# A change to a kernel

A Trainium2 kernel in raw Bass. Each change is traced through the code before it is run; then its result is given, and at the end why.

## The inputs

From the reference program:

~~~python
kernel_name = 'mk_adaln_d2_jaxref_r8_0a8568'
~~~

The reference program's inputs, by name, type and shape:

~~~text
L0_attn_x: float32 [8, 512, 128]
L0_attn_ddlerp_w: float32 [128, 128]
L0_attn_mix_r: float32 [128]
L0_attn_mix_k: float32 [128]
L0_attn_mix_v: float32 [128]
L0_attn_mix_g: float32 [128]
L0_attn_mix_w: float32 [128]
L0_attn_r_w: float32 [128, 128]
L0_attn_k_w: float32 [128, 128]
L0_attn_v_w: float32 [128, 128]
L0_attn_g_w: float32 [128, 128]
L0_attn_w_w: float32 [128, 128]
L0_attn_out_w: float32 [128, 128]
L0_attn_gn_weight: float32 [128]
L0_attn_gn_bias: float32 [128]
L0_ffn_ln_scale: float32 [128]
L0_ffn_ln_bias: float32 [128]
L0_ffn_gate_w: float32 [8, 128]
L0_ffn_Wg: float32 [8, 128, 256]
L0_ffn_Wu: float32 [8, 128, 256]
L0_ffn_Wd: float32 [8, 256, 128]
L0_ffn_sWg: float32 [128, 256]
L0_ffn_sWu: float32 [128, 256]
L0_ffn_sWd: float32 [256, 128]
L0_c: float32 [8, 128]
L0_wmod: float32 [128, 768]
L1_attn_pos_emb: float32 [1024, 128]
L1_attn_global_memory: float32 [1, 64, 128]
L1_attn_conv_w: float32 [128, 128, 4]
L1_attn_conv_b: float32 [128]
L1_attn_gate_w: float32 [256, 128]
L1_attn_gate_b: float32 [128]
L1_attn_out_w: float32 [128, 128]
L1_attn_out_b: float32 [128]
L1_ffn_Wgate: float32 [128, 8]
L1_ffn_bgate: float32 [8]
L1_ffn_W1: float32 [8, 128, 256]
L1_ffn_b1: float32 [8, 256]
L1_ffn_W2: float32 [8, 128, 256]
L1_ffn_b2: float32 [8, 256]
L1_ffn_Wg: float32 [8, 256, 256]
L1_ffn_bg: float32 [8, 256]
L1_ffn_Wl: float32 [8, 256, 256]
L1_ffn_bl: float32 [8, 256]
L1_ffn_W3: float32 [8, 256, 128]
L1_ffn_b3: float32 [8, 128]
L1_c: float32 [8, 128]
L1_wmod: float32 [128, 768]
~~~

## The kernel

This version passes the check below. Parts that the changes do not touch are left out, as marked.

~~~python
from contextlib import ExitStack
import concourse.bass as bass
from concourse import mybir
F32 = mybir.dt.float32
I32 = mybir.dt.int32
U32 = mybir.dt.uint32
ALU = mybir.AluOpType
ACT = mybir.ActivationFunctionType
AX = mybir.AxisListType.X
P = 128
NB, T = 8, 512
NT = T // P
H, DH = 16, 8
E, F = 8, 256
FC = F // P
WIN = 64
G = 64
HG = 4
NHG = H // HG
CAP = NB * T + P
MAXB = 2 * NB * T // P + E
YPAD = 2 * NB * T
ROW = P + 2
HB = 4
PASSES = MAXB // (2 * HB)
L1 = PASSES * 2 * HB
LN_EPS, GN_EPS, ROUTE_EPS = 1e-5, 0.00064, 1e-5
DECAY = 0.5 * 0.6065306597126334
RSQRT_MAGIC = 0x5F3759DF
(V_MIXR, V_MIXK, V_MIXV, V_MIXG, V_MIXW, V_GNW, V_GNB, V_LNS, V_LNB, V_CONVB, V_GATEB, V_B1) = range(12)
NV = V_B1
C_ID, C_CEN, C_AVG, C_ONE, C_TRI, C_HEAD, C_IOTA = 0, P, 2 * P, 3 * P, 4 * P, 5 * P, 5 * P + H
C_BASE = C_IOTA + E
C_DST = C_BASE + E
C_BLK = C_DST + 2 * NT
NC = C_BLK + MAXB
W_DD, W_R, W_K, W_V, W_G, W_W, W_O = range(7)
M_GA, M_SB, M_CB, M_GB = range(4)
def build(nc, io):
    nc.disable_value_cache = True
    with ExitStack() as ctx:
        def sb(name, shape, dt=F32):
            return ctx.enter_context(nc.sbuf_tensor(name, shape, dt))
        def sem(name):
            return ctx.enter_context(nc.semaphore(name))
        bank = [ctx.enter_context(nc.psum_tensor(f"bank{i}", [P, 512], F32)) for i in range(8)]
# ... lines 47 to 80 left out
        X = x[:, :, :]
# ... lines 82 to 94 left out
        lgT = [rows[:, 3:5, :], w0d_rows[:, 0:2, :]]
        oT = w0d_rows[:, 2, :]
        xhf = w0d_rows[:, 3, :].rearrange("p (t d) -> p t d", t=NT)
        h2T1 = rows[:, 8, :]
# ... lines 99 to 104 left out
        region = sb("region", [P, H, T])
# ... lines 106 to 126 left out
        bT = rows[:, 8:10, :].rearrange("p a (c n) -> p (a c) n", c=2)
        bO = rows[:, 10:12, :].rearrange("p a (c n) -> p (a c) n", c=2)
        bG = region[:, 0:2, :].rearrange("p a (c n) -> p (a c) n", c=2)
        bYs = tuple(r.rearrange("p h (k d) -> p h k d", k=HB) for r in (region[:, 2:4, :], hh[:, :, :]))
# ... lines 131 to 170 left out
        M_NAMES = "ld00 ld01 ld10 ld11 sc00 sc01 sc10 sc11 tin xT up s z tz zT dn s2 g o to oT out yb y".split()
# ... lines 172 to 174 left out
            def __missing__(self, name):
                assert name in names, name
                self[name] = sem(name)
                return self[name]
        S = Semaphores()
        R_STEPS = (19, 18)
        ROUTE_BANK = (6, 2)
        block = ctx.enter_context(nc.Block())
        def bc(ap, n, axis):
            ap = ap.unsqueeze(axis)
            shape = list(ap.shape)
            shape[axis] = n
            return ap.to_broadcast(shape)
# ... lines 188 to 204 left out
        SCAT = 2 * NT * 16
        TAB_STEPS, Q_STEPS, MOD_STEPS = 17, 12, 6
        SCALE = float(DH) ** -0.5
        NU = NT * 2 * NHG
# ... lines 209 to 212 left out
        def score_bank(u):
            return (0, 1, 7)[u % NU % 3]
        def steps(b, u):
            return b * total_steps + STEP_OF[u] if u >= 0 else (b - 1) * total_steps + STEP_OF[u + NU]
# ... lines 217 to 224 left out
        def passes(eng, l, body):
            with eng.Fori(0, PASSES // 2) as i:
                body(i * 2 + l * PASSES, i, 0, False)
                body(i * 2 + (l * PASSES + 1), i, 1, False)
            body((l + 1) * PASSES - 1, PASSES // 2, 0, True)
        def experts_of(engine, l, g):
            n = (g - l * PASSES) * 2 * HB
            ap = tab[0:1, 1, n:n + 2 * HB] if isinstance(n, int) else tab[0:1, 1, bass.ds(n, 2 * HB)]
            return nc.values_load_multi_w_load_instructions(ap, engines=[engine], min_val=0, max_val=E - 1,
                                                             skip_runtime_bounds_check_because="the table's second row is the expert's number cut at E - 1")[1]
        def uses(l, i, p):
            return i + l * ((PASSES + 1) // 2 - p)
        def blk(ap, l, g, h, k):
            n = (g - l * PASSES) * 2 * HB + h * HB + k
            return ap[:, n:n + 1] if isinstance(n, int) else ap[:, bass.ds(n, 1)]
        TICKS = 2 * DH
# ... lines 241 to 251 left out
        def settled(eng):
            eng.sem_inc(S["settled"], 1)
        def pad_rows(eng, engine, e0):
            rows_ = nc.values_load_multi_w_load_instructions(padrow[0:1, e0:e0 + E // 2], engines=[engine], min_val=0,
                                                             max_val=(E - 1) * CAP + NB * T)[1]
            for e in range(e0, e0 + E // 2):
                eng.dma_start(io["slots"][bass.ds(rows_[e - e0], P), :], io["padrows"][e * P:(e + 1) * P, :]).then_inc(S["pad"], 16)
# ... lines 259 to 268 left out
            def load_mods(l, b):
                sp.dma_start(mrow[:, :, :].rearrange("p k d -> p (k d)"),
                             io["mods"][l, bass.ds(b, 1), :].squeeze(0).partition_broadcast(P)).then_inc(S["load_m"], 16)
# ... lines 272 to 283 left out
                def load_next(g, i, p):
                    for h in range(2):
                        sp.wait_ge(S[f"m_sc{p}{h}"], uses(l, i, p) * 16 * HB)
                        settled(sp)
                        load_half(g, p, h)
# ... lines 289 to 297 left out
            def all_scattered(l):
                for p in range(2):
                    for h in range(2):
                        sp.wait_ge(S[f"m_sc{p}{h}"], uses(l + 1, 0, p) * 16 * HB)
            def one(ap, b):
                return ap[b:b + 1] if isinstance(b, int) else ap[bass.ds(b, 1)]
            def load_a(b):
                sp.dma_start(xa, one(xsrc, b).squeeze(0)).then_inc(S["load_a"], 16)
            def front(b, p):
                pass
# ... lines 308 to 334 left out
            def load_front(b):
                sp.dma_start(xf, one(xres, b).squeeze(0)).then_inc(S["load_f"], 16)
                sp.dma_start(yin, one(yres, b).squeeze(0)).then_inc(S["load_f"], 16)
                sp.dma_start(mgb, one(io["mods"][0, :, M_GB * P:(M_GB + 1) * P], b).squeeze(0).partition_broadcast(P)).then_inc(S["load_f"], 16)
            def store_front(b):
                sp.wait_ge(S["c_x0"], b * 3 + 3)
                settled(sp)
                sp.dma_start(one(xres, b).squeeze(0), xf).then_inc(S["st_xf"], 16)
                sp.wait_ge(S["st_xf"], b * 16 + 16)
                settled(sp)
            def front(b, p):
                load_front(b)
                store_front(b)
# ... lines 348 to 378 left out
        def _(v):
            V = nc.vector
# ... lines 381 to 391 left out
                def link(ins, wait=True):
                    n[0] += 1
                    ins.then_inc(s, 1)
                    if wait:
                        v.wait_ge(s, b * R_STEPS[layer] + n[0])
# ... lines 397 to 433 left out
                def link(ins):
                    n[0] += 1
                    ins.then_inc(s, 1)
                    v.wait_ge(s, (b + layer * NB) * Q_STEPS + n[0])
# ... lines 438 to 452 left out
            def start_counts():
                V.tensor_copy(base[:, 0, :], consts[:, C_BASE:C_BASE + E]).then_inc(S["prep_q"], 1)
                V.tensor_copy(dcur[:, :, :].rearrange("p k t -> p (k t)"), consts[:, C_DST:C_DST + 2 * NT]).then_inc(S["prep_q"], 1)
# ... lines 456 to 458 left out
                def link(ins):
                    n[0] += 1
                    ins.then_inc(s, 1)
                    v.wait_ge(s, layer * TAB_STEPS + n[0])
# ... lines 463 to 483 left out
            def experts(l):
                def m(x):
                    return S["m_" + x]
# ... lines 487 to 497 left out
                def second(h):
                    v.wait_ge(S["load_bias"], 32)
                    for k in range(HB + 1):
                        n = g * 2 * HB + h * HB + k
                        if k < HB:
                            v.wait_ge(m("dn"), n - L1 + 1)
                            V.tensor_tensor(bS[:, k, :], bank[k][:, :], bgl[:, bass.ds(ex_of[h][k], 1), :].squeeze(1), ALU.add).then_inc(m("s2"), 1)
                        if k:
                            v.wait_ge(m("g"), n)
                            V.tensor_tensor(bO[:, k - 1, :], bG[:, k - 1, :], bS[:, k - 1, F:2 * F], ALU.mult).then_inc(m("o"), 1)
                def last(h):
                    for k in range(HB):
                        n = g * 2 * HB + h * HB + k
                        v.wait_ge(m("out"), g * 2 * HB + (h + 1) * HB)
                        V.tensor_tensor(bYb[:, k, :], bank[7][:, k * P:(k + 1) * P], b3[:, bass.ds(ex_of[h][k], 1), :].squeeze(1), ALU.add).then_inc(m("yb"), 1)
# ... lines 513 to 533 left out
                passes(v, l, body)
            def add_experts(b, sem_, X, gate, yin=yin):
                y = yin[:, :, 0, :]
                V.tensor_tensor(y, y, yin[:, :, 1, :], ALU.add).then_inc(S[sem_], 1)
                v.wait_ge(S[sem_], 3 * b + 1)
                V.tensor_tensor(y, y, bc(gate, NT, 1), ALU.mult).then_inc(S[sem_], 1)
                v.wait_ge(S[sem_], 3 * b + 2)
                V.tensor_tensor(X, X, y, ALU.add).then_inc(S[sem_], 1)
                v.wait_ge(S[sem_], 3 * b + 3)
# ... lines 543 to 582 left out
            def stats_first(b):
                v.wait_ge(S["load_a"], 16 * b + 16)
                ln_stats(xa, "ln1_st", b, statsf, mvf)
            hs, h = hT[:, 0:T], hT[:, 1:T + 1]
            def shift(b):
                v.wait_ge(S["a_hT"], b + 1)
                V.tensor_tensor(dT, h, hs, ALU.subtract).then_inc(S["a_d"], 1)
# ... lines 590 to 599 left out
            def lerp_rv(b, p):
                v.wait_ge(S["a_B"], b + 1)
                V.scalar_tensor_tensor(out=xvs[p], in0=bT_, scalar=vecs[:, V_MIXV:V_MIXV + 1], in1=aT_,
                                       op0=ALU.mult, op1=ALU.add).then_inc(S["a_xv"], 1)
                V.scalar_tensor_tensor(out=xrs[p], in0=bT_, scalar=vecs[:, V_MIXR:V_MIXR + 1], in1=aT_,
                                       op0=ALU.mult, op1=ALU.add).then_inc(S["a_xr"], 1)
            def gate(b, p):
                v.wait_ge(S["a_tg"], b + 1)
                V.scalar_tensor_tensor(out=gss[p], in0=tg, scalar=1.0, in1=bank[2][:, :], op0=ALU.add,
                                       op1=ALU.mult).then_inc(S["a_gs"], 1)
            def keyed(b, p, j):
                v.wait_ge(S["a_vrep"], b * DH + j + 1)
                V.tensor_tensor(kv[:, j % 2, :], kSs[p], bank[3][:, :], ALU.mult).then_inc(S["a_kv"], 1)
            def scan(b, p, j, first):
                v.wait_ge(S["a_kv"], b * DH + j + 1)
                if j >= 2 or not first:
                    v.wait_ge(S["a_pr"], b * DH + j - 1)
                V.tensor_tensor_scan(out=st[:, j % 2, :], data0=decs[p], data1=kv[:, j % 2, :], initial=0.0,
                                     op0=ALU.mult, op1=ALU.add).then_inc(S["a_scan"], 1)
            def head_norm(b, part):
                n = [8 * part]
                def link(ins):
                    n[0] += 1
                    ins.then_inc(S["a_gn"], 1)
                    v.wait_ge(S["a_gn"], b * 16 + n[0])
# ... lines 625 to 640 left out
            def residual(b):
                v.wait_ge(S["load_b0"], 32 * b + 32)
                v.wait_ge(S["a_proj"], b + 1)
                V.tensor_tensor(Xf, Xf, bank[6][:, :], ALU.add).then_inc(S["a_x"], 1)
                v.wait_ge(S["a_x"], b + 1)
                ln_stats(X, "ln2_st", b)
# ... lines 647 to 654 left out
            def shared_product(b, c):
                v.wait_ge(S["b_su"], b * FC + c + 1)
                V.tensor_tensor(a_sb[:, c, :], s_sb[:, c, :], bank[(1, 5)[c]][:, :], ALU.mult).then_inc(S["b_a"], 1)
            def add_shared(b):
                v.wait_ge(S["load_d"], 32 * b + 32)
                v.wait_ge(S["b_y"], b + 1)
                V.tensor_tensor(acc, bank[6][:, :].rearrange("p (t d) -> p t d", t=NT), bc(mgd, NT, 1),
                                ALU.mult).then_inc(S["b_x"], 1)
                v.wait_ge(S["b_x"], 2 * b + 1)
                V.tensor_tensor(xd, xd, acc, ALU.add).then_inc(S["b_x"], 1)
            def front(b, p):
                stats_first(b)
                shift(b)
                lerp(b)
                lerp_rv(b, p)
                gate(b, p)
            def step(i, p, units, prev, nxt, prev2):
                a, b, c, q = i + 1, i - 1, i - 2, 1 - p
                for t in range(TICKS):
# ... lines 674 to 681 left out
                    if nxt:
# ... lines 683 to 690 left out
                        if t == 14:
                            gate(a, q)
                    if prev2:
                        if t == 1:
# ... lines 695 to 717 left out
            def add_front(b, p):
                v.wait_ge(S["load_f"], 48 * b + 48)
                add_experts(b, "c_x0", xf, mgb)
            def stats_front(b, p):
                ln_stats(xf, "ln1_st", b + NB, statsf, mvf)
            def positions(b, p):
                v.wait_ge(S["c_hT"], b + 1)
                V.tensor_tensor(xTs[p], xTs[p], posT[:, :], ALU.add).then_inc(S["c_xT"], 1)
            def global_keys(b, p, hg):
                hs = slice(hg * HG, (hg + 1) * HG)
                v.wait_ge(S["c_comp"], b + 1)
                V.tensor_tensor(gm[p][:, hs, :], bc(gtT[:, :], HG, 1), bc(headmask[:, hs], 2 * G, 2), ALU.mult).then_inc(S["c_gm"], 1)
# ... lines 730 to 759 left out
            def mix(b, p):
# ... lines 761 to 764 left out
                v.wait_ge(S["c_mix"], b + 1)
                V.scalar_tensor_tensor(out=oT, in0=eT, scalar=0.5, in1=lgT[p][:, 0, :], op0=ALU.mult,
                                       op1=ALU.add).then_inc(S["c_oT"], 1)
            def residual(b, p):
                v.wait_ge(S["load_k"], 32 * b + 32)
                v.wait_ge(S["c_proj"], b + 1)
                V.tensor_tensor(Xf, Xf, bank[2][:, :], ALU.add).then_inc(S["c_x"], 1)
                v.wait_ge(S["c_x"], b + 1)
                ln_stats(X, "ln2_st", b + NB)
            def modulate(b, p):
                v.wait_ge(S["c_xh2"], 4 * b + 4)
                v.wait_ge(S["pay_free"], NB + b + 1)
                V.tensor_tensor(h2, xh[:, :, :], bc(mrow[:, M_CB, :], NT, 1), ALU.mult).then_inc(S["c_h2"], 1)
                v.wait_ge(S["c_h2"], 2 * b + 1)
                V.tensor_tensor(h2, h2, bc(mrow[:, M_SB, :], NT, 1), ALU.add).then_inc(S["c_h2"], 1)
            def front(b, p):
                add_front(b, p)
                stats_front(b, p)
                positions(b, p)
                for hg in range(NHG):
                    global_keys(b, p, hg)
# ... lines 786 to 831 left out
        def _(p):
            G_ = nc.gpsimd
# ... lines 834 to 840 left out
            def normalise(s_xh, b, xh=xh, x=x, mv=mv, rstd=rstd):
                for t in range(NT):
                    if t == 0:
                        settled(p)
                    G_.tensor_scalar(xh[:, t, :], x[:, t, :], mv[:, t, 0:1], rstd[:, t:t + 1], ALU.subtract,
                                     ALU.mult).then_inc(S[s_xh], 1)
# ... lines 847 to 856 left out
            def scattered(l, b):
                p.wait_ge(S["scattered"], (b + l * NB) * SCAT + SCAT)
                p.sem_inc(S["pay_free"], 1)
# ... lines 860 to 870 left out
            def norm_first(b):
                ln_scale("ln1_st", "ln1_rs", b, vepsf, mvf, rstdf)
                normalise("a_xh1", b, xha, xa, mvf, rstdf)
            def decay(b, p_):
                p.wait_ge(S["a_tz"], b + 1)
                settled(p)
                G_.tensor_scalar(decs[p_], decs[p_], 1.0, DECAY, ALU.add, ALU.mult).then_inc(S["a_dec"], 1)
            def received(b, j, first):
                p.wait_ge(S["a_scan"], b * DH + j + 1)
                p.wait_ge(S["a_rS"], b * DH + j + 1)
                if j >= 2 or not first:
                    p.wait_ge(S["a_acc"], b * DH + j - 1)
                G_.tensor_tensor(pr[:, j % 2, :], st[:, j % 2, :], rS[:, j % 2, :], ALU.mult).then_inc(S["a_pr"], 1)
            def front(b, p_):
                norm_first(b)
                decay(b, p_)
# ... lines 887 to 914 left out
            def norm_front(b, q):
                ln_scale("ln1_st", "ln1_rs", b + NB, vepsf, mvf, rstdf)
                normalise("c_xh1", b, xhf, xf, mvf, rstdf)
            def local_keys(b, q, half):
                p.wait_ge(S["c_xT"], b + 1)
                settled(p)
                for h in range(H):
                    G_.tensor_scalar(xm[half][:, h, :], xTs[q][:, half * 2 * P:(half + 1) * 2 * P], headmask[:, h:h + 1], None,
                                     ALU.mult).then_inc(S["c_xm"], 1)
            def gated_out(b):
                p.wait_ge(S["load_k"], 32 * b + 32)
                G_.tensor_tensor(owg[:, :], wo1[:, :], mrow[:, M_GA, :], ALU.mult).then_inc(S["c_owg"], 1)
                G_.tensor_tensor(obg[:, :], outb[:, :], mrow[0:1, M_GA, :], ALU.mult).then_inc(S["c_owg"], 1)
            def difference(b, q):
                p.wait_ge(S["c_nev"], b * NT + NT)
                G_.tensor_tensor(dT, lgT[q][:, 1, :], lgT[q][:, 0, :], ALU.subtract).then_inc(S["c_dl"], 1)
            def front(b, q):
                norm_front(b, q)
                local_keys(b, q, 0)
# ... lines 934 to 939 left out
                        p.wait_ge(S["c_S"], i * NU)
                    local_keys(i, q, 1)
                if prev:
                    gated_out(b)
                    difference(b, q_)
                if nxt:
                    p.wait_ge(S["c_S"], i * NU + NU // 2)
                    local_keys(i + 1, q_, 0)
                if prev:
                    ln_scale("ln2_st", "ln2_rs", b + NB)
                    normalise("c_xh2", b)
                    scatter(1, b, 0)
                    scatter(1, b, 1)
                    scattered(1, b)
            attention_rows(p, front, step)
            results(1)
        @block.scalar
        def _(a):
            A = nc.scalar
            a.wait_ge(S["load_w"], 16 * len(loads))
            for l in range(2):
                A.activation(siluc[:, l, :], cT[:, l, :], ACT.Silu).then_inc(S["silu_c"], 1)
            a.wait_ge(S["small_ev"], 4)
            a.wait_ge(S["prep_v"], 30)
            def vec(i):
                return vecs[:, i:i + 1]
            def col(l, k, b):
                return modT[:, l, k, b:b + 1] if isinstance(b, int) else modT[:, l, k, bass.ds(b, 1)]
            def second_copy(l, b):
                a.wait_ge(S["a_h2" if l == 0 else "c_h2"], 2 * b + 2)
                A.activation(pay[:, 1, :, 0:P], h2, ACT.Copy).then_inc(S["copied"], 1)
            def modulate_first(b):
                a.wait_ge(S["a_tr"], b + 1)
                A.activation(hT[:, 1:T + 1], bank[0][:, :], ACT.Identity, scale=col(0, 1, b), bias=col(0, 0, b)).then_inc(S["a_hT"], 1)
            def decide(b):
                a.wait_ge(S["a_dd"], b + 1)
                A.activation(tT, bank[1][:, :], ACT.Tanh).then_inc(S["a_t1"], 1)
                a.wait_ge(S["a_t1"], b + 1)
                A.activation(tT, tT, ACT.Tanh, scale=0.5).then_inc(S["a_t2"], 1)
            def key(b, p):
                a.wait_ge(S["a_k"], b + 1)
                A.activation(kSs[p], bank[0][:, :], ACT.Copy).then_inc(S["a_kS"], 1)
            def decay(b, p):
                a.wait_ge(S["a_z"], b + 1)
                A.activation(decs[p], bank[1][:, :], ACT.Tanh, scale=0.5).then_inc(S["a_tz"], 1)
            def gate_tanh(b):
                a.wait_ge(S["a_g"], b + 1)
                A.activation(tg, bank[2][:, :], ACT.Tanh, scale=0.5).then_inc(S["a_tg"], 1)
            def reception(b, j, first):
                a.wait_ge(S["a_rrep"], b * DH + j + 1)
                if j >= 2 or not first:
                    a.wait_ge(S["a_pr"], b * DH + j - 1)
                A.activation(rS[:, j % 2, :], bank[4][:, :], ACT.Copy).then_inc(S["a_rS"], 1)
            def squares(b):
                a.wait_ge(S["a_acc"], (b + 1) * DH)
                A.activation(accS, bank[7][:, :], ACT.Copy).then_inc(S["a_sq"], 1)
                A.activation(sq, bank[7][:, :], ACT.Square).then_inc(S["a_sq"], 1)
            def front(b, p):
                modulate_first(b)
                decide(b)
                key(b, p)
                decay(b, p)
                gate_tanh(b)
            def step(i, p, units, prev, nxt, prev2):
                n, b, c, q = i + 1, i - 1, i - 2, 1 - p
                for t in range(TICKS):
                    if prev and t == 0:
                        squares(b)
                    if units and t % 2 == 0:
                        reception(i, t // 2, not prev)
                    if nxt:
                        if t == 5:
                            modulate_first(n)
                        if t == 7:
                            decide(n)
                        if t == 10:
                            key(n, q)
                        if t == 11:
                            decay(n, q)
                        if t == 13:
                            gate_tanh(n)
                    if prev2:
                        if t == 1:
                            a.wait_ge(S["r_sorted"], c + 1)
                            A.activation(ex[:, :, :], ex[:, :, :], ACT.Exp).then_inc(S["r_exp"], 1)
                            for k in range(FC):
                                a.wait_ge(S["b_uv"], c * FC + k + 1)
                                A.activation(s_sb[:, k, :], bank[(0, 2)[k]][:, :], ACT.Silu).then_inc(S["b_su"], 1)
                    if prev:
                        if t == 7:
                            a.wait_ge(S["a_onT"], b + 1)
                            A.activation(y1, bank[5][:, :], ACT.Identity, scale=gnv[:, 0:1], bias=gnv[:, 1:2]).then_inc(S["a_y1"], 1)
                        if t == 14:
                            second_copy(0, b)
                            a.wait_ge(S["a_h2p"], b + 1)
                            A.activation(h2T, bank[5][:, :], ACT.Copy).then_inc(S["a_h2T"], 1)
            recurrent_rows(a, front, step)
            def experts(l):
                def m(x):
                    return S["m_" + x]
                def num(h, k):
                    return g * 2 * HB + h * HB + k
                def inputs_T(h):
                    a.wait_ge(m("tin"), 2 * g + h + 1)
                    A.activation(bxT[:, h % 2, :], bank[4][:, :], ACT.Copy).then_inc(m("xT"), 1)
                def turned(h, k, s_in, s_out):
                    a.wait_ge(m(s_in), num(h, k) + 1 - (L1 if s_in == "to" else 0))
                    A.activation(bT[:, k, :], bank[5 + k % 2][:, 0:2 * P], ACT.Copy).then_inc(m(s_out), 1)
                def gate(h, k):
                    if l == 0:
                        a.wait_ge(m("up"), num(h, k) + 1)
                        A.activation(bG[:, k, :], bank[k][:, 0:F], ACT.Silu).then_inc(m("g"), 1)
                    else:
                        a.wait_ge(m("s2"), num(h, k) - L1 + 1)
                        A.activation(bG[:, k, :], bS[:, k, 0:F], ACT.Silu).then_inc(m("g"), 1)
                def weigh(h, k):
                    if l == 0:
                        a.wait_ge(m("out"), num(h, HB - 1) + 1)
                    else:
                        a.wait_ge(m("yb"), num(h, k) - L1 + 2)
                    src = bank[7][:, k * P:(k + 1) * P] if l == 0 else bYb[:, k, :]
                    A.activation(bY[:, h, k, :], src, ACT.Copy, scale=xin[:, h, k, P:P + 1]).then_inc(m("y"), 1)
                if l == 0:
                    a.sem_inc(m("y"), 1)
                def gates(*hk):
                    for h, k in hk:
                        gate(h, k)
                def weighs(h):
                    for k in range(HB):
                        weigh(h, k)
                def z_T(*hk):
                    for h, k in hk:
                        turned(h, k, "tz", "zT")
                def body(g_, i_, p, last):
                    nonlocal g, xin, bY
                    g, xin, bY = g_, xins[p], bYs[p]
                    if l == 0:
                        gates((0, 0), (0, 1), (0, 2), (0, 3))
                        inputs_T(1)
                        z_T((0, 0), (0, 1), (0, 2))
                        gate(1, 0)
                        z_T((0, 3))
                        gates((1, 1), (1, 2))
                        weighs(0)
                        gate(1, 3)
                        if not last:
                            inputs_T(2)
                        z_T((1, 0), (1, 1), (1, 2), (1, 3))
                        weighs(1)
                    else:
                        def end(h):
                            for k in range(HB):
                                turned(h, k, "to", "oT")
                        inputs_T(1)
                        z_T((0, 0), (0, 1))
                        gate(0, 0)
                        z_T((0, 2))
                        gate(0, 1)
                        z_T((0, 3))
                        gates((0, 2), (0, 3))
                        end(0)
                        z_T((1, 0), (1, 1))
                        gate(1, 0)
                        z_T((1, 2))
                        weigh(0, 0)
                        gate(1, 1)
                        z_T((1, 3))
                        weigh(0, 1)
                        gate(1, 2)
                        weigh(0, 2)
                        gate(1, 3)
                        weigh(0, 3)
                        if not last:
                            inputs_T(2)
                        end(1)
                        weighs(1)
                a.wait_ge(S["m_tab"], (l + 1) * TAB_STEPS)
                pad_rows(a, mybir.EngineType.Activation, E // 2)
                g, xin, bY = l * PASSES, None, None
                inputs_T(0)
                passes(a, l, body)
            experts(0)
            def modulate_front(b, p):
                a.wait_ge(S["c_tr"], b + 1)
                A.activation(xTs[p], bank[2][:, :], ACT.Identity, scale=col(1, 1, b), bias=col(1, 0, b)).then_inc(S["c_hT"], 1)
            def compressed(b):
                a.wait_ge(S["c_conv"], b + 1)
                A.activation(gtT[:, 0:G], bank[2][:, 0:G], ACT.Identity, bias=vec(V_CONVB)).then_inc(S["c_comp"], 1)
            def local_values(b, p):
                a.wait_ge(S["c_va_t"], b + 1)
                A.activation(vaug[p][:, :, :, 0:DH].rearrange("p t h c -> p (t h) c"),
                             bank[2][:, :].rearrange("p (a c) -> p a c", c=DH), ACT.Copy).then_inc(S["c_va"], 1)
            def global_values(b, p):
                a.wait_ge(S["c_gaug_t"], b + 1)
                A.activation(gaug[p][:, :, 0:DH], bank[2][:, 0:P].rearrange("p (h c) -> p h c", c=DH), ACT.Copy).then_inc(S["c_gaug"], 1)
            def exps(b, u):
                src = (u // NHG) % 2
                parts = [(0, P, 0, P)] if src == 0 else [(0, WIN, 0, WIN), (WIN, P, WIN, P)]
                a.wait_ge(S["c_sub"], steps(b, u))
                for (p0, p1, k0, k1) in parts:
                    e_ = eS[src][p0:p1, u % 2, :, k0:k1]
                    A.activation(e_, e_, ACT.Exp, scale=SCALE).then_inc(S["c_exp"], 1)
            def evac(b, u, first):
                a.wait_ge(S["c_tr2"], b * NU + u + 1)
                if u >= 2 or not first:
                    a.wait_ge(S["c_pv"], b * NU + u - 1)
                A.activation(eT2[:, u % 2, :, :], bank[3 + u % 2][:, :].rearrange("p (h k) -> p h k", h=HG),
                             ACT.Copy).then_inc(S["c_ev"], 1)
            def mixed_T(b, p, t):
                a.wait_ge(S["c_ntr"], b * NT + t + 1)
                A.activation(lgT[p][:, :, t * P:(t + 1) * P], bank[5 + t % 2][:, 0:2 * P].rearrange("p (s k) -> p s k", s=2),
                             ACT.Copy).then_inc(S["c_nev"], 1)
            def gate_tanh(b):
                a.wait_ge(S["c_gate"], b + 1)
                A.activation(tT, bank[2][:, :], ACT.Tanh, scale=0.5, bias=gnv[:, 2:3]).then_inc(S["c_tm"], 1)
            def front(b, p):
                modulate_front(b, p)
                compressed(b)
                local_values(b, p)
                global_values(b, p)
            def step(i, p, units, prev, nxt):
                b, q = i - 1, 1 - p
                for u in range(NU):
                    if units:
                        exps(i, u)
                        if u >= 2:
                            evac(i, u - 2, not prev)
                    if u < 2 and prev:
                        evac(b, NU + u - 2, False)
                    if u % (2 * NHG) == 6 and units and u > 6:
                        mixed_T(i, p, u // (2 * NHG) - 1)
                    if u == 6 and prev:
                        mixed_T(b, q, NT - 1)
                    if nxt:
                        if u == 8:
                            modulate_front(i + 1, q)
                        if u == 13:
                            compressed(i + 1)
                        if u == 15:
                            local_values(i + 1, q)
                        if u == 17:
                            global_values(i + 1, q)
                    if prev:
                        if u == 18:
                            gate_tanh(b)
                        if u == 27:
                            second_copy(1, b)
                        if u == 28:
                            a.wait_ge(S["c_h2p"], b + 1)
                            A.activation(h2T1, bank[2][:, :], ACT.Copy).then_inc(S["c_h2T"], 1)
                        if u == 30:
                            a.wait_ge(S["r_sorted"], b + NB + 1)
                            A.activation(ex[:, :, :], ex[:, :, :], ACT.Exp).then_inc(S["r_exp"], 1)
            attention_rows(a, front, step)
            experts(1)
        @block.tensor
        def _(t_):
            M = nc.tensor.matmul
            def tile(i):
                return slice(i * P, (i + 1) * P)
            def transposes(out_bank, src):
                for t in range(NT):
                    ins = nc.tensor.transpose(out_bank[:, tile(t)], src[:, t, :], ident)
                return ins
            def project(out, src, layer):
                for t in range(NT):
                    ins = M(out[:, tile(t)], src[:, tile(t)], owg[:, :], start=True, stop=layer == 0)
                    if layer == 1:
                        ins = M(out[:, tile(t)], ones1[:, :], obg[:, :], start=False, stop=True)
                return ins
            def logits(layer, h2T=h2T):
                for t in range(NT):
                    ins = M(bank[ROUTE_BANK[layer]][:, t * E:(t + 1) * E], h2T[:, tile(t)], gatec[:, layer, :], start=True, stop=True)
                return ins
            def rank(l, b):
                t_.wait_ge(S["q_m"], b + l * NB + 1)
                ms = msum[:, :, :].rearrange("p t e -> p (t e)")
                M(bank[ROUTE_BANK[l]][:, 64:64 + NT * E], consts[:, C_TRI:C_TRI + P], ms, start=True, stop=True)
                M(bank[ROUTE_BANK[l]][:, 128:128 + NT * E], consts[:, C_ONE:C_ONE + P], ms, start=True, stop=True).then_inc(S["q_p"], 1)
            t_.wait_ge(S["load_w"], 16 * len(loads))
            t_.wait_ge(S["prep_v"], 30)
            t_.wait_ge(S["silu_c"], 2)
            M(bank[7][:, 0:E], avg, gatetmp[:, :], start=True, stop=True)
            M(bank[7][:, E:2 * E], lnb_bc, gate0[:, :], start=True, stop=True)
            for l in range(2):
                for k, chunk in enumerate((0, 1, 3, 4)):
                    o = 64 + (l * 4 + k) * NB
                    ins = M(bank[7][:, o:o + NB], wmod[:, l, tile(chunk)], siluc[:, l, :], start=True, stop=True)
            ins.then_inc(S["small_mm"], 1)
            for l in range(2):
                M(bank[l][0:NB, 0:3 * P], siluc[:, l, :], wmod[:, l, 2 * P:5 * P], start=True, stop=True)
                M(bank[l][0:NB, 3 * P:4 * P], siluc[:, l, :], wmod[:, l, 5 * P:6 * P], start=True, stop=True).then_inc(S["mod_mm"], 1)
            t_.wait_ge(S["mod_done"], MOD_STEPS)
            t_.wait_ge(S["small_ev"], 4)
            def first_T(b):
                t_.wait_ge(S["a_xh1"], 4 * b + 4)
                transposes(bank[0], xha).then_inc(S["a_tr"], 1)
            def decide(b):
                t_.wait_ge(S["a_hT"], b + 1)
                M(bank[1][:, :], wa0[:, W_DD, :], hT[:, 0:T], start=True, stop=True).then_inc(S["a_dd"], 1)
            def mixed(b, out, w, i, s):
                t_.wait_ge(S["a_B"], b + 1)
                M(out[:, :], wa0[:, w, :], aT_, start=True, stop=False)
                M(out[:, :], wmix[:, i, :], bT_, start=False, stop=True).then_inc(S[s], 1)
            def key(b):
                mixed(b, bank[0], W_K, 0, "a_k")
            def decay(b):
                mixed(b, bank[1], W_W, 2, "a_z")
            def gate(b):
                mixed(b, bank[2], W_G, 1, "a_g")
            def repeated(b, p, j, first):
                if j == 0:
                    t_.wait_ge(S["a_xr"], b + 1)
                if j or not first:
                    t_.wait_ge(S["a_kv"], b * DH + j)
                M(bank[3][:, :], wrep[:, 1, j, :], xvs[p], start=True, stop=True).then_inc(S["a_vrep"], 1)
                if j or not first:
                    t_.wait_ge(S["a_rS"], b * DH + j)
                M(bank[4][:, :], wrep[:, 0, j, :], xrs[p], start=True, stop=True).then_inc(S["a_rrep"], 1)
            def accumulate(b, j, first):
                if j == 0 and not first:
                    t_.wait_ge(S["a_sq"], 2 * b)
                t_.wait_ge(S["a_pr"], b * DH + j + 1)
                for t in range(NT):
                    ins = M(bank[7][:, tile(t)], pr[:, j % 2, tile(t)], center, start=(j == 0 and t == 0),
                            stop=(j == DH - 1 and t == NT - 1), skip_group_check=True)
                ins.then_inc(S["a_acc"], 1)
            def front(b, p):
                first_T(b)
                decide(b)
                key(b)
                decay(b)
                gate(b)
            def up(b, c):
                M(bank[(0, 2)[c]][:, :], wsh[:, tile(c)], h2T, start=True, stop=True)
                M(bank[(1, 5)[c]][:, :], wsh[:, F + c * P:F + (c + 1) * P], h2T, start=True, stop=True).then_inc(S["b_uv"], 1)
            def step(i, p, units, prev, nxt, prev2):
                a, b, c, q = i + 1, i - 1, i - 2, 1 - p
                for t in range(TICKS):
                    if units:
                        if t % 2 == 0:
                            repeated(i, p, t // 2, not prev)
                            if t:
                                accumulate(i, t // 2 - 1, not prev)
                        if t == TICKS - 1:
                            accumulate(i, DH - 1, not prev)
                    if prev2:
                        if t == 0:
                            t_.wait_ge(S["a_h2T"], c + 1)
                            logits(0).then_inc(S["a_lg"], 1)
                            if nxt or units or prev:
                                t_.wait_ge(S["a_gs"], c + 2)
                            up(c, 0)
                        if t == 1:
                            up(c, 1)
                        if t == 2:
                            rank(0, c)
                        if t == 4:
                            t_.wait_ge(S["q_f"], (c + 1) * Q_STEPS)
                            t_.wait_ge(S["b_a"], c * FC + FC)
                            for k in range(NT):
                                for f in range(FC):
                                    ins = M(bank[6][:, tile(k)], a_sb[:, f, tile(k)], wshd[:, f, :], start=f == 0, stop=f == FC - 1)
                            ins.then_inc(S["b_y"], 1)
                    if nxt:
                        if t == 5:
                            first_T(a)
                        if t == 6:
                            decide(a)
                        if t == 10:
                            key(a)
                        if t == 11:
                            decay(a)
                        if t == 12:
                            gate(a)
                    if prev:
                        if t == 7:
                            t_.wait_ge(S["a_on"], b + 1)
                            transposes(bank[5], on).then_inc(S["a_onT"], 1)
                        if t == 9:
                            t_.wait_ge(S["a_owg"], b + 1)
                            t_.wait_ge(S["a_y"], b + 1)
                            if prev2:
                                t_.wait_ge(S["b_x"], 2 * c + 1)
                            project(bank[6], y1, 0).then_inc(S["a_proj"], 1)
                        if t == 14:
                            t_.wait_ge(S["a_h2"], 2 * b + 2)
                            transposes(bank[5], h2).then_inc(S["a_h2p"], 1)
            recurrent_rows(t_, front, step)
            def experts(l):
                def m(x):
                    return S["m_" + x]
                def num(h, k):
                    return g * 2 * HB + h * HB + k
                def inputs_T(h):
                    q = par ^ (h // 2)
                    x_ = xins[q]
                    t_.wait_ge(m(f"ld{q}{h % 2}"), (uses(l, i + (h // 2) * par, q) + 1) * 16 * HB)
                    for k in range(HB):
                        ins = nc.tensor.transpose(bank[4][:, tile(k)], x_[:, h % 2, k, 0:P], ident)
                    ins.then_inc(m("tin"), 1)
                def up(h, k):
                    if k == 0:
                        if h == 0:
                            ex = experts_of(mybir.EngineType.PE, l, g)
                            ex_of[0], ex_of[1] = ex[:HB], ex[HB:]
                        t_.wait_ge(m("xT"), 2 * g + h + 1)
                    w = (w0uv if l == 0 else w12)[:, bass.ds(ex_of[h][k], 1), :].squeeze(1)
                    if h and l == 0:
                        t_.wait_ge(m("z"), num(h, k) - HB + 1)
                    if h and l == 1:
                        t_.wait_ge(m("s2"), num(h, k) - L1 - HB + 1)
                    M(bank[k][:, :], bxT[:, h, tile(k)], w, start=True, stop=True).then_inc(m("up"), 1)
                def turn(h, k, src, s_in, s_out, s_free):
                    n = num(h, k) - (L1 if s_in == "o" else 0)
                    t_.wait_ge(m(s_in), n + 1)
                    if k >= 2:
                        t_.wait_ge(m(s_free), n - 1)
                    for c in range(FC):
                        ins = nc.tensor.transpose(bank[5 + k % 2][:, tile(c)], src[:, k, tile(c)], ident)
                    ins.then_inc(m(s_out), 1)
                def second(h, k):
                    t_.wait_ge(m("zT"), num(h, k) + 1)
                    for c in range(FC):
                        ins = M(bank[k][:, :], bT[:, k, tile(c)], wgl[:, bass.ds(ex_of[h][k], 1), c, :].squeeze(1), start=c == 0, stop=c == FC - 1)
                    ins.then_inc(m("dn"), 1)
                def out(h, k):
                    t_.wait_ge(m("zT" if l == 0 else "oT"), num(h, k) - l * L1 + 1)
                    if k == 0:
                        t_.wait_ge(m("y" if l == 0 else "yb"), num(h, 0) - l * L1 + 1)
                    w = w0d if l == 0 else w1d
                    for c in range(FC):
                        ins = M(bank[7][:, tile(k)], bT[:, k, tile(c)], w[:, bass.ds(ex_of[h][k], 1), c, :].squeeze(1), start=c == 0, stop=c == FC - 1)
                    ins.then_inc(m("out"), 1)
                t_.wait_ge(S["m_tab"], (l + 1) * TAB_STEPS)
                t_.wait_ge(S["load_w2"], 16 * len(loads_later))
                def ups(h):
                    for k in range(HB):
                        up(h, k)
                def z_turn(*hk):
                    for h, k in hk:
                        turn(h, k, bZ, "z", "tz", "zT")
                def body(g_, i_, p, last):
                    nonlocal g, i, par
                    g, i, par = g_, i_, p
                    if l == 0:
                        ups(0)
                        inputs_T(1)
                        z_turn((0, 0), (0, 1))
                        out(0, 0)
                        z_turn((0, 2))
                        up(1, 0)
                        out(0, 1)
                        z_turn((0, 3))
                        up(1, 1)
                        out(0, 2)
                        up(1, 2)
                        out(0, 3)
                        up(1, 3)
                        if not last:
                            inputs_T(2)
                        z_turn((1, 0), (1, 1))
                        out(1, 0)
                        z_turn((1, 2))
                        out(1, 1)
                        z_turn((1, 3))
                        out(1, 2)
                        out(1, 3)
                    else:
                        def middle(h):
                            z_turn((h, 0), (h, 1))
                            second(h, 0)
                            z_turn((h, 2))
                            second(h, 1)
                            z_turn((h, 3))
                            second(h, 2)
                            second(h, 3)
                        def end(h):
                            turn(h, 0, bO, "o", "to", "oT")
                            turn(h, 1, bO, "o", "to", "oT")
                            out(h, 0)
                            turn(h, 2, bO, "o", "to", "oT")
                            out(h, 1)
                            turn(h, 3, bO, "o", "to", "oT")
                            out(h, 2)
                            out(h, 3)
                        ups(0)
                        inputs_T(1)
                        middle(0)
                        ups(1)
                        end(0)
                        middle(1)
                        if not last:
                            inputs_T(2)
                        end(1)
                g, i, par, ex_of = l * PASSES, 0, 0, [None, None]
                inputs_T(0)
                passes(t_, l, body)
            experts(0)
            def front_T(b):
                t_.wait_ge(S["c_xh1"], 4 * b + 4)
                transposes(bank[2], xhf).then_inc(S["c_tr"], 1)
            def compress(b, p):
                t_.wait_ge(S["c_xT"], b + 1)
                for k in range(4):
                    ins = M(bank[2][:, 0:G], convw[:, k, :], xTs[p][:, k:4 * G:4], start=k == 0, stop=k == 3)
                ins.then_inc(S["c_conv"], 1)
            def local_values(b, p):
                t_.wait_ge(S["c_comp"], b + 1)
                for t in range(NT):
                    ins = nc.tensor.transpose(bank[2][:, tile(t)], xTs[p][:, tile(t)], ident)
                ins.then_inc(S["c_va_t"], 1)
            def global_values(b):
                t_.wait_ge(S["c_va"], b + 1)
                nc.tensor.transpose(bank[2][:, 0:P], gtT[:, :], ident).then_inc(S["c_gaug_t"], 1)
            def scores(b, p, u, first):
                t, src, hg = u // (2 * NHG), (u // NHG) % 2, u % NHG
                last = max(w for w in range(-NU, u) if score_bank(w) == score_bank(u))
                if last >= 0 or not first:
                    t_.wait_ge(S["c_sub"], steps(b, last))
                q = xTs[p][:, tile(t)]
                if src == 0:
                    if t == 0:
                        t_.wait_ge(S["c_gm"], b * NHG + hg + 1)
                    keys = gm[p][:, hg * HG:(hg + 1) * HG, :]
                else:
                    if t % 2 == 0:
                        t_.wait_ge(S["c_xm"], (b * 2 + t // 2) * H + (hg + 1) * HG)
                    keys = xm[t // 2][:, hg * HG:(hg + 1) * HG, tile(t % 2)]
                M(bank[score_bank(u)][:, :], q, keys, start=True, stop=True).then_inc(S["c_S"], 1)
            def turn(b, u, first):
                src = (u // NHG) % 2
                t_.wait_ge(S["c_exp"], steps(b, u))
                if u >= 2 or not first:
                    t_.wait_ge(S["c_ev"], b * NU + u - 1)
                for h in range(HG):
                    ins = nc.tensor.transpose(bank[3 + u % 2][:, tile(h)], eS[src][:, u % 2, h, :], ident)
                ins.then_inc(S["c_tr2"], 1)
            def values(b, p, u):
                t, src, hg = u // (2 * NHG), (u // NHG) % 2, u % NHG
                t_.wait_ge(S["c_ev"], b * NU + u + 1)
                for h in range(HG):
                    head = hg * HG + h
                    o = (src * H + head) * (DH + 1)
                    val = gaug[p][:, head, :] if src == 0 else vaug[p][:, t, head, :]
                    ins = M(bank[5 + t % 2][:, o:o + DH + 1], eT2[:, u % 2, h, :], val, start=True, stop=True)
                ins.then_inc(S["c_pv"], 1)
            def turn_out(b, t, first):
                t_.wait_ge(S["c_nrm"], b * 2 * NT + 2 * t + 2)
                if t or not first:
                    t_.wait_ge(S["c_nev"], b * NT + t)
                for s in range(2):
                    ins = nc.tensor.transpose(bank[5 + t % 2][:, tile(s)], pvn[:, s, :, :].rearrange("p h c -> p (h c)"), ident)
                ins.then_inc(S["c_ntr"], 1)
            def front(b, p):
                front_T(b)
                compress(b, p)
                local_values(b, p)
                global_values(b)
            def step(i, p, units, prev, nxt):
                b, q = i - 1, 1 - p
                for u in range(NU):
                    if units:
                        if u == 2:
                            t_.wait_ge(S["c_va"], i + 1)
                            t_.wait_ge(S["c_gaug"], i + 1)
                        scores(i, p, u, not prev)
                        if u >= 3:
                            turn(i, u - 3, not prev)
                        if u >= 4:
                            values(i, p, u - 4)
                    if prev:
                        if u < 3:
                            turn(b, NU + u - 3, False)
                        if u < 4:
                            values(b, q, NU + u - 4)
                    if u % (2 * NHG) == 6 and units and u > 6:
                        turn_out(i, u // (2 * NHG) - 1, not prev)
                    if u == 6 and prev:
                        turn_out(b, NT - 1, False)
                    if nxt:
                        if u == 8:
                            front_T(i + 1)
                        if u == 13:
                            compress(i + 1, q)
                        if u == 15:
                            local_values(i + 1, q)
                        if u == 17:
                            global_values(i + 1)
                    if prev:
                        if u == 19:
                            if nxt:
                                t_.wait_ge(S["c_gaug"], i + 2)
                            t_.wait_ge(S["c_nev"], b * NT + NT)
                            M(bank[2][:, :], gwT[:, 0, :], lgT[q][:, 1, :], start=True, stop=False)
                            M(bank[2][:, :], gwT[:, 1, :], lgT[q][:, 0, :], start=False, stop=True).then_inc(S["c_gate"], 1)
                        if u == 23:
                            t_.wait_ge(S["c_owg"], 2 * b + 2)
                            t_.wait_ge(S["c_oT"], b + 1)
                            project(bank[2], oT, 1).then_inc(S["c_proj"], 1)
                        if u == 28:
                            t_.wait_ge(S["c_h2"], 2 * b + 2)
                            transposes(bank[2], h2).then_inc(S["c_h2p"], 1)
                        if u == 30:
                            t_.wait_ge(S["c_h2T"], b + 1)
                            logits(1, h2T1).then_inc(S["c_lg"], 1)
                        if u == 31:
                            rank(1, b)
            attention_rows(t_, front, step)
            experts(1)
def kernel(**inputs):
    import numpy as np
    import concourse.bacc as bacc
    from concourse.bass_utils import run_bass_kernel_spmd
    v = {k: np.asarray(a) for k, a in inputs.items()}
    C = np.ascontiguousarray
    ins = {}
    ins["x"] = C(v["L0_attn_x"])
    eye = np.eye(P, dtype=np.float32)
    group = np.kron(np.eye(H, dtype=np.float32), np.ones((DH, DH), np.float32))
    ins["consts"] = C(np.concatenate([eye, eye - group / DH, np.full((P, P), 1.0 / P, np.float32),
                                      np.ones((P, P), np.float32), np.triu(np.ones((P, P), np.float32), 1),
                                      np.kron(np.eye(H, dtype=np.float32), np.ones((DH, 1), np.float32)),
                                      np.tile(np.arange(E, dtype=np.float32), (P, 1)),
                                      np.tile(np.arange(E, dtype=np.float32) * CAP, (P, 1)),
                                      (2 * (np.arange(NT)[None, None] * P + np.arange(P)[:, None, None])
                                       + np.arange(2)[None, :, None]).reshape(P, 2 * NT),
                                      np.tile(np.arange(MAXB, dtype=np.float32), (P, 1))], axis=1).astype(np.float32))
    cols = [v["L0_attn_mix_" + c] for c in "rkvgw"]
    cols = [cols[0], cols[1], cols[2], cols[3], cols[4], v["L0_attn_gn_weight"], v["L0_attn_gn_bias"],
# ... lines 1570 to 1597 left out
    io = {n: nc.dram_tensor("in_" + n, a.shape, F32, kind="ExternalInput").ap() for n, a in ins.items()}
    io["out"] = nc.dram_tensor("out_x", (NB, T, P), F32, kind="ExternalOutput").ap()
    io["xres"] = nc.dram_tensor("xres", (NB, T, P), F32, kind="Internal").ap()
    io["mods"] = nc.dram_tensor("mods", (2, NB, 4 * P), F32, kind="Internal").ap()
    io["slots"] = nc.dram_tensor("slots", (E * CAP + E * P, ROW), F32, kind="Internal").ap()
    io["y"] = nc.dram_tensor("y", (YPAD + 2 * E * P, P), F32, kind="Internal").ap()
# ... lines 1604 to 1607 left out
~~~

## The check

Each version is built for the chip and then run in the instruction-level simulator with its race detector on. The run must end, and the outputs must be finite and agree with the reference within bounds. A version can fail by a data race, a semaphore race, a deadlock, NaN or inf, wrong values, a read of memory that it has not written, or a refusal by the build. The simulator fills memory that was never written with NaN and refuses most reads of bytes that still belong to an earlier tile. The race detector takes semaphore waits and drains, with what follows from them, as order. Queue order serves between TensorE's matmuls and transposes, except in the row-tile case below; on another engine it does not order a compute instruction's write after an earlier compute instruction's read, whatever the distance. It also counts as data races, when nothing orders them, two engines on one PSUM bank and 32-partition quadrant, reads included; two matmuls from different row tiles of one tiling mode into one bank and quadrant; and two Pool instructions in which different Q7 cores both read or both write the same 16 partitions, the cores being counted from each operand's start partition. A wait on an engine's compute instruction covers its earlier compute instructions. Most reads of SBUF or PSUM bytes last written under another tensor's name are refused, padding included.

## Change 1, to the kernel above

~~~diff
--- before.py
+++ after.py
@@ -1087,8 +1087,8 @@
                         z_T((1, 0), (1, 1), (1, 2), (1, 3))
                         weighs(1)
                     else:
-                        def end(h):
-                            for k in range(HB):
+                        def o_T(*hk):
+                            for h, k in hk:
                                 turned(h, k, "to", "oT")
                         inputs_T(1)
                         z_T((0, 0), (0, 1))
@@ -1096,8 +1096,11 @@
                         z_T((0, 2))
                         gate(0, 1)
                         z_T((0, 3))
-                        gates((0, 2), (0, 3))
-                        end(0)
+                        o_T((0, 0))
+                        gate(0, 2)
+                        o_T((0, 1))
+                        gate(0, 3)
+                        o_T((0, 2), (0, 3))
                         z_T((1, 0), (1, 1))
                         gate(1, 0)
                         z_T((1, 2))
@@ -1105,13 +1108,15 @@
                         gate(1, 1)
                         z_T((1, 3))
                         weigh(0, 1)
+                        o_T((1, 0))
                         gate(1, 2)
                         weigh(0, 2)
+                        o_T((1, 1))
                         gate(1, 3)
-                        weigh(0, 3)
                         if not last:
                             inputs_T(2)
-                        end(1)
+                        o_T((1, 2), (1, 3))
+                        weigh(0, 3)
                         weighs(1)
                 a.wait_ge(S["m_tab"], (l + 1) * TAB_STEPS)
                 pad_rows(a, mybir.EngineType.Activation, E // 2)
@@ -1413,10 +1418,10 @@
                             second(h, 1)
                             z_turn((h, 3))
                             second(h, 2)
+                            turn(h, 0, bO, "o", "to", "oT")
                             second(h, 3)
+                            turn(h, 1, bO, "o", "to", "oT")
                         def end(h):
-                            turn(h, 0, bO, "o", "to", "oT")
-                            turn(h, 1, bO, "o", "to", "oT")
                             out(h, 0)
                             turn(h, 2, bO, "o", "to", "oT")
                             out(h, 1)
~~~

### Trace

1. Hunks in order.
 - Hunk 1 (Activation, layer 1): `end(h)` becomes `o_T(*hk)`. It touches `bT`, banks 5 and 6, `m_to` and `m_oT`.
 - Hunk 2 (Activation): `gates((0, 2), (0, 3)); end(0)` becomes `o_T(0,0)`, `gate(0,2)`, `o_T(0,1)`, `gate(0,3)`, `o_T(0,2)`, `o_T(0,3)`. It touches `bT`, `bG`, `m_oT`, `m_g`.
 - Hunk 3 (Activation): `o_T(1,0)` goes before `gate(1,2)`, and `o_T(1,1)` before `gate(1,3)`. `weigh(0, 3)` moves from before `inputs_T(2)` to after `o_T((1, 2), (1, 3))`. It touches `bT`, `bYb`, `bY`, `m_oT`, `m_yb`, `m_y`.
 - Hunk 4 (Tensor, layer 1): `turn(h,0,bO,...)` moves before `second(h, 3)` and `turn(h,1,bO,...)` directly after it, both inside `middle`. It touches banks 5 and 6, `bO`, `m_o`, `m_to`.

2. PSUM reuse by the moved turns. `turn` waits on `s_free` only when `k >= 2`, so k = 0 and 1 rely on what precedes them.
 - Is bank 5 free at `turn(h,0,bO)`? Its last user is z turn (h,2). `second(h,2)` just before waits `m("zT") >= num(h,2)+1`, which is the Activation copy out of bank 5. Free.
 - Is bank 6 free at `turn(h,1,bO)`? `second(h,3)` waits `zT >= num(h,3)+1`, the copy of z (h,3) out of bank 6. Free.
 - `turn(h,2,bO)` waits `oT >= n-1`, which is oT (h,0), and k = 3 waits oT (h,1). Both close.
 - z turns (1,0) and (1,1) follow `out(0,3)`, whose wait on oT (0,3) covers both banks.

3. `bT` reuse. `turned(h,k,"to","oT")` overwrites `bT[:, k, :]`, which `second(h,k)` reads.
 - The `to` of (h,0) now comes after `second(h,2)`, so it covers `second(h,0)`. Slot 0 is safe.
 - The `to` of (h,1) comes after `second(h,3)`, which covers slots 0 to 3.
 - z copies of half 1 wait on `tz` (1,k), turned after `out(0,3)` has been issued, so the reads by `out(0,k)` are covered. PE matmuls complete in program order, so this holds.

4. Does half 0 deadlock? Take g = L, the first pass, with counts relative to L1.
 - PE `turn(0,0,bO)` waits `o >= 1`. Vector's `second` at k = 1 needs dn 2 (issued), then g for (0,0).
 - Activation's `gate(0,0)` follows z_T (0,0) and (0,1), and needs s2 = 1. Met.
 - PE `second(0,3)` needs zT 4. Activation reaches it after `gate(0,1)`, needing s2 = 2. Met.
 - PE `turn(0,1,bO)` waits `o >= 2`, which needs dn 3 and g (0,1). Met.
 - Activation `o_T(0,0)` needs to 1, `gate(0,2)` needs s2 3, and `o_T(0,1)` needs to 2. `gate(0,3)` needs s2 4 from dn 4. `ups(1)` needs s2 up to 4. All are reachable.
 - `o_T(0,2)` needs `out(0,0)` and `turn(0,2)`, hence oT 1 and o 3; g (0,2) has been given. `o_T(0,3)` likewise. No cycle.

5. Does half 1 deadlock?
 - `weigh(0,0)` and `weigh(0,1)` need yb from `last(0)`, which waits for out 4. PE reaches that in `end(0)`.
 - `o_T(1,0)` needs `turn(1,0,bO)`: o 5, hence g (1,0), already given. `o_T(1,1)` needs `second(1,3)` with zT (1,3), already copied, and g (1,1), already given.
 - `inputs_T(2)` on Activation precedes `o_T((1,2),(1,3))`. On PE, `inputs_T(2)` precedes `end(1)`, where `turn(1,2)` stands. The orders agree.
 - `out(1,0)` waits `yb >= num(1,0)-L1+1`, which is the four adds of half 0. That comes from Vector and not from `weigh(0,3)`. No cycle, and a middle pass only adds 2*HB to each count that goes by `num`.

6. `bO` and `bG`. Vector writes `bO[:, k-1, :]` for half 1 after a wait on dn of half 1. That lies after every `turn(0,k,bO)` on PE. The next `gate(1,k)` rewrites `bG[:, k, :]` after s2 (1,k), which Vector issues after o (0,k). Both close.

7. `weigh(0, 3)` has moved. It reads `bYb[:, 3, :]`: `src = ... else bYb[:, k, :]`. The buffer has no half index, so half 1 uses the same bytes. Their writer is Vector's `last(h)`: `v.wait_ge(m("out"), g * 2 * HB + (h + 1) * HB)`, then `V.tensor_tensor(bYb[:, k, :], bank[7]...)`.
 - What holds the `last(1)` write of slot 3 until `weigh(0,3)` has read? Only the `out` wait stands in `last`.
 - `out(1,3)` waits `m("oT") >= num(1,3)-L1+1`, which is 8 in the first pass. Before the change Activation issued `weigh(0,3)` ahead of `end(1)`, so oT = 8 covered it.
 - Now Activation issues oT 7, oT 8 and then `weigh(0,3)`. oT 8 no longer covers the read.

8. Other paths from `weigh(0,3)` to `last(1)`.
 - Its own signal is `m("y")`. In layer 1 `out` waits on `yb`, not `y`, so PE gets no order from it.
 - The Activation signals that Vector and PE take before out 8 are g (1,3), zT up to (1,3), xT from `inputs_T(2)` and oT up to 8. All are issued before `weigh(0,3)`.
 - `inputs_T(2)` on PE waits for a load into the other parity's `xins`. Its reuse goes by the scatters of that buffer's earlier use, not by this pass's `weigh`.
 - Slots 0 to 2 are safe: `weigh(0,0)`, `weigh(0,1)` and `weigh(0,2)` still precede oT (1,1).
 - The Vector `body` of the experts is left out. The former code closed this reuse without any wait on `y`, and the printed `last` has none.

9. Could timing hide it? `weigh(0,3)` has its data as early as yb 5 but sits behind oT 8. Once oT 8 is signalled, PE does two short matmuls and Vector then adds slots 0 to 2 before slot 3, so the read probably finishes first and values may be right. The detector takes waits as order, and none joins the two. The same pair recurs in every layer-1 pass.

10. Remaining places. `weighs(1)` reads `bYb` at the end of the body. The next pass's `last(0)` needs its oT (0,3), issued later on Activation, so it is covered. The `yb` thresholds of `weigh(0,3)`, and of `weigh(1,k)` behind it, are unchanged and `y` keeps its order. No new operand type appears: the same activations and transposes are only reordered.

11. Weighing. Deadlock, PSUM reuse and `bT` reuse close. The fault left is the write of `bYb[:, 3, :]` by `last(1)` against the read by Activation's `weigh(0, 3)`, unordered once oT (1,3) precedes that read. It depends on no rare schedule, since the missing edge is there in each layer-1 pass. The forecast is a data race in SBUF, with the unprinted Vector `body` as the only doubt.

Verdict before the run: it fails with a data race (chance of passing: 8 in 100).

### Result

The version failed with a data race.

~~~text
RaceCondition: Single-core race (core 0)
WRITE(region) without proper synchronization with prior op READ(region) which is Activation instruction #1187, but this WRITE is only synchronized with Activation instructions through #1186.
Prior Instruction I-16972 : ACT Activation wait:S[m_yb]>=R[Activation_tmp_16969] out=[dt.float32@region_set+1408:[[8192, 128], [1, 128]]] in=[dt.float32@region_set+2432:[[8192, 128], [1, 128]], 0, dt.float32@xin_set+518:[[1040, 128], [1, 1]], 0] func=ActivationFunctionType.Copy  update:S[m_y]++1
Current Instruction I-9329 : DVE TensorTensor out=[dt.float32@region_set+2432:[[8192, 128], [1, 128]]] in=[dt.float32@bank7_set+384:[[512, 128], [1, 128]], dt.float32@w0d_set:R[DVE_tmp_9334][[2048, 128], [1, 128]]] op=AluOpType.add  update:S[m_yb]++1
  Fil
~~~

## Trying a fix

Step 7 found it: `region_set+2432` and `bank7_set+384` are slot 3 of `last(1)`; Activation #1187 is `weigh(0, 3)`, and cover ends at #1186, oT (1,3). The repair tried here issues that read before oT (1,3), which `out(1, 3)` awaits; oT (1,2) can stay ahead.

~~~diff
--- before.py
+++ after.py
@@ -1116,6 +1116,7 @@
                         if not last:
                             inputs_T(2)
-                        o_T((1, 2), (1, 3))
+                        o_T((1, 2))
                         weigh(0, 3)
+                        o_T((1, 3))
                         weighs(1)
                 a.wait_ge(S["m_tab"], (l + 1) * TAB_STEPS)
~~~

Now oT (1,3) covers `weigh(0, 3)`, so `out(1, 3)` and the wait in `last(1)` for all eight outs order the write. The read needs only the yb count of half 0, which `out(1, 0)` also needs, so no cycle appears. The counts of oT and y keep their order. Doubt remains over the unprinted Vector `body` and a fault hidden behind the first race, but the other reuse closes in the printed lines. Chance of passing: 92 in 100.

The patched version passed the check.

The run confirms that the read placed before oT (1,3) closes the race, and that no second fault lay behind it in the simulator; the patched version was not run on a chip. It cures the fault with no added wait. It gives up one position of hunk 3: oT (1,3) again follows `weigh(0, 3)`, while oT (1,2) stays ahead. The other moves were run only together, not one by one.

## Why change 1 failed

The deciding rule is that an overwrite by another engine must wait for the earlier read itself, for a compute instruction that follows it on the reading engine, or for something that covers it. It comes from the check's race detector, which takes waits as order. Before the change, `weigh(0, 3)` stood ahead of `end(1)`, so the oT count that `out(1, 3)` takes covered the read.

The Trainium skill's architecture page says that engines synchronise only through semaphores, so the edge is missing on a chip too. Two matmuls and three Vector adds stand between oT 8 and the slot 3 write, so the read would probably win. Actual harm: not run.

The trace in hindsight. The forecast was right, by the real cause. Steps 7 and 8 decided it: step 7 holds and found the lost cover, and step 8 rightly found no second path. One item in step 8's list is false for the printed Tensor code: the `xT` of `inputs_T(2)` is waited for only by the next pass's `ups(0)`, after out 8. The conclusion stands, since that signal is issued before `weigh(0, 3)` in any case.

Step 8's words on `inputs_T(2)` and on the Vector `body` rested partly on left-out lines (`load_half`, the rest of `body`). The result settles that neither gave an order. Step 9's timing estimate stays not run. The patched version keeps the moved turns and copies of steps 2 to 6, and its pass supports those closings in the simulator, taken together.

To carry over. When a read is moved later on an engine past the increment that another engine's overwrite waits for, check whether that increment was the only thing covering the read, above all where two halves share one buffer with no half index.
